# A change to a kernel

A Trainium2 kernel in raw Bass. Each change is traced through the code before it is run; then its result is given, and at the end why.

## The inputs

From the reference program:

~~~python
kernel_name = 'mk_seq_postln_d2_jaxref_r8_1aa134'
~~~

The reference program's inputs, by name, type and shape:

~~~text
L0_attn_x: float32 [4, 512, 128]
L0_attn_Wq: float32 [128, 128]
L0_attn_bq: float32 [128]
L0_attn_Wk: float32 [128, 128]
L0_attn_bk: float32 [128]
L0_attn_Wv: float32 [128, 128]
L0_attn_bv: float32 [128]
L0_attn_Wo: float32 [128, 128]
L0_attn_bo: float32 [128]
L0_attn_norm_q_w: float32 [128]
L0_attn_norm_k_w: float32 [128]
L0_ffn_w_q: float32 [128, 512]
L0_ffn_w_k: float32 [128, 512]
L0_ffn_w_gate: float32 [128, 64]
L0_ffn_value_experts: float32 [8, 8, 128, 64]
L0_ffn_output_experts: float32 [8, 8, 64, 128]
L1_attn_wq: float32 [128, 128]
L1_attn_wk: float32 [128, 128]
L1_attn_wv: float32 [128, 128]
L1_attn_wo: float32 [128, 128]
L1_attn_wg1: float32 [128, 128]
L1_attn_wg2: float32 [128, 128]
L1_attn_norm_w: float32 [128]
L1_ffn_W1: float32 [8, 128, 512]
L1_ffn_b1: float32 [8, 512]
L1_ffn_W2: float32 [8, 512, 128]
L1_ffn_b2: float32 [8, 128]
L1_ffn_Wr: float32 [128, 8]
L1_ffn_br: float32 [8]
~~~

## The kernel

This version passes the check below. Parts that the changes do not touch are left out, as marked.

~~~python
from contextlib import ExitStack
import numpy as np
import concourse.bass as bass
from concourse import mybir
F32, BF16, F32R, U32 = mybir.dt.float32, mybir.dt.bfloat16, mybir.dt.float32r, mybir.dt.uint32
ALU, ACT, AX = mybir.AluOpType, mybir.ActivationFunctionType, mybir.AxisListType
B, S, D = 4, 512, 128
P = 128
T = S // P
H0, HD = 16, 8
GROUP = 4
GROUPS = H0 // GROUP
PARTS = 3
# ... lines 14 to 19 left out
HF, FD, EF = 8, 64, 8
HE = HF * EF
# ... lines 22 to 27 stand in the diff
NEG = -3.0e38
LEVELS = 9
# ... lines 30 to 33 left out
EM, HID = 8, 512
HC = HID // P
RING = 4
# ... lines 37 to 47 stand in the diff
    ffn_done=1, ffn_link=40,
# ... lines 49 to 61 stand in the diff
    + HALF_UNITS + [1.3] * (2 * (TILES_H + OUT_LAG + 1)) + [1, 1] + [1] * LN_UNITS,
    gla=[2, 1.5, 1.5] + [0.7] * 21 + [2.6] + [0.7, 0.7, 0.7, 2.2] * LEVELS + [1, 2] + [1] * 3 + [1, 1, 1] + [1] * LN_UNITS,
# ... lines 64 to 72 stand in the diff
        order.append(turn)
        at[turn] += left[turn].pop(0)
    return order
# ... lines 76 to 92 stand in the diff
def counter(batch):
    pair, which = batch
    def at(name, n):
        if name in PER_PAIR:
            return pair * PER_PAIR[name] + n
        return pair * (2 * PER[name]) + (which * PER[name] + n)
    return at
def build(nc, ins, out, upto=4, steps=None, counts=None, NB=B):
    nc.disable_value_cache = True
    with ExitStack() as ctx:
        def sb(name, shape, dt=F32):
            return ctx.enter_context(nc.sbuf_tensor(name, shape, dt))
# ... lines 105 to 109 left out
        passed = ctx.enter_context(nc.semaphore("passed"))
        class_b_idle = ctx.enter_context(nc.semaphore("class_b_idle"))
        bank = [ctx.enter_context(nc.psum_tensor(f"bank{i}", [P, 512], F32)) for i in range(8)]
        q_scr = nc.dram_tensor("q_scr", (PARTS, HD, H0, S), BF16).ap()
        m_scr = nc.dram_tensor("m_scr", (GROUPS, PARTS, GROUP * T, P), BF16).ap()
        k_scr = nc.dram_tensor("k_scr", (PARTS, HD, H0, S), BF16).ap()
        w = {}
        loads = []
        def weight(name, shape, dt=F32):
            t = sb(name, shape, dt)
            w[name] = t
            loads.append((t, ins[name]))
        weight("cols", [P, 4])
        for name in ("wq0", "wk0", "wv0", "bv_row"):
            weight(name, [P, P])
# ... lines 125 to 131 stand in the diff
        weight("b2c", [P, EM])
        weight("wr", [P, EM])
# ... lines 134 to 143 left out
        experts = sb("experts", [P, 16 * S])
# ... lines 145 to 148 left out
        x_tok = sb("x_tok", [P, 2, T, P])
        x_chan = sb("x_chan", [P, 2, S])
# ... lines 151 to 157 left out
        m_tok = sb("m_tok", [P, H0 * T])
# ... lines 159 to 167 left out
        tiles_b = sb("tiles_b", [P, 6, S])
        probs_b = sb("probs_b", [P, RING, S])
        f_q = sb("f_q", [P, HALF, S], F32R)
        f_k = sb("f_k", [P, HALF, 2, S], F32R)
# ... lines 172 to 186 left out
        block = ctx.enter_context(nc.Block())
        @block.sync
# ... lines 189 to 200 stand in the diff
                    for t, src in loads[n_first:]:
                        sp.dma_start(t[:], src).then_inc(loaded, 16)
# ... lines 203 to 210 left out
                for c in range(PARTS):
                    dst = stack[PARTS * HD * c:PARTS * HD * (c + 1), 0].rearrange("r h s -> r (h s)")
                    src = q_scr[c].rearrange("d h s -> d (h s)").unsqueeze(0).to_broadcast([PARTS, HD, H0 * S])
# ... lines 214 to 216 left out
                sp.wait_ge(s["ones_in"], at("ones_in", 1))
                src = k_scr.rearrange("c d h s -> (c d) (h s)").unsqueeze(0).to_broadcast([PARTS, PARTS * HD, H0 * S])
                sp.dma_start(stack[0:PROD_ROWS, 1].rearrange("r h s -> r (h s)"), src).then_inc(s["stack_in"], 16)
                yield
# ... lines 221 to 226 stand in the diff
                    g, i = divmod(u, SLOTS)
                    if i == SLOTS - 1 and g < GROUPS:
                        sp.wait_ge(s["m_rows"], at("m_rows", g + 1))
                        sp.dma_start(m_scr[g].rearrange("c r p -> r c p"), m_row[:, g]).then_inc(s["m_out"], 16)
# ... lines 231 to 235 left out
                    yield
                for _ in range(2 + LN_UNITS):
# ... lines 238 to 260 stand in the diff
                sp.wait_ge(s["stored"], at("stored", 16))
                sp.sem_inc(passed, 1)
                yield
# ... lines 264 to 272 stand in the diff
        def turn_bank(first):
            return B7 if first else A1
        def class_a_free(eng, stage, batch):
            pair, which = batch
# ... lines 277 to 287 left out
        def class_b_free(eng, stage, batch):
            pair, which = batch
            if stage == "ffn":
                eng.wait_ge(s["l0_done"], counter(batch)("l0_done", 1))
# ... lines 292 to 302 stand in the diff
        def _(pool):
            pool.memset(ones[:], 1.0).then_inc(const_ready, 1)
# ... lines 305 to 312 left out
            pool.sem_inc(class_b_idle, 1)
            def l0(batch, first=False):
                at, par = counter(batch), batch[1] % 2
                class_a_free(pool, "l0", batch)
# ... lines 317 to 323 stand in the diff
                for _ in range(len(UNIT_TIMES["l0"])):
                    yield
            def ffn(batch):
                at = counter(batch)
                class_b_free(pool, "ffn", batch)
                yield from waits(1 + len(HALF_UNITS) + T * EF + 1)
                for half in range(2):
                    if half:
                        yield from waits(len(HALF_UNITS))
                    for u in range(TILES_H + OUT_LAG + 1):
                        if u < TILES_H:
                            j = TILES_H * half + u
                            pool.wait_ge(s["fst_exp"], at("fst_exp", j + 1))
                            pool.sem_inc(passed, 1)
                            pool.affine_select(out=probs_b[:, j % RING, 0:P], in_=probs_b[:, j % RING, 0:P],
                                               compare_op=ALU.is_ge, fill=0.0, base=0, pattern=[[1, P]],
                                               channel_multiplier=-1).then_inc(s["fst_cut"], 1)
                        yield
                        yield
                yield from waits(2 + LN_UNITS)
            def gla(batch):
                yield from waits(len(UNIT_TIMES["gla"]))
            def moe(batch, refill=False):
                yield from waits(len(UNIT_TIMES["moe"]))
            two_by_two(pool, NB // 2, l0, ffn, gla, moe)
        @block.tensor
        def _(pe):
            pe.wait_ge(first_loaded, 16 * n_first)
            pe.wait_ge(const_ready, POOL_CONSTS + 1)
            def mm(o, l, r, start=True, stop=True):
                return pe.matmul(o, lhsT=l, rhs=r, start=start, stop=stop, skip_group_check=True)
            def turn_tiles(dst, src):
                for t in range(T):
                    last = pe.transpose(dst[:, t * P:(t + 1) * P], src(t), w["ident"][:])
                return last
            def l0(batch, first=False):
# ... lines 360 to 366 stand in the diff
                for t in range(T):
                    last = mm(bank[A2][:, t * P:(t + 1) * P], xT[:, t * P:(t + 1) * P], w["wv0"][:])
                last.then_inc(s["proj"], 1)
# ... lines 370 to 372 left out
                    mm(bank[A0 + n][:], ones[:], tiles_a[:, 2 + n, :]).then_inc(s["msq"], 1)
# ... lines 374 to 380 left out
                pe.wait_ge(s["rs"], at("rs", 2))
                yield
                for u in range(LEAD + GROUPS * SLOTS):
                    g, i = divmod(u, SLOTS)
# ... lines 385 to 391 stand in the diff
                            pe.wait_ge(s["m_rows"], at("m_rows", g))
                        mm(bank[to][:], stack[0:PROD_ROWS, 0, h, t * P:(t + 1) * P],
# ... lines 394 to 400 left out
                    if u >= LEAD:
# ... lines 402 to 407 left out
                        if i < GROUP * T:
                            h, kt = GROUP * g + i % GROUP, i // GROUP
                            to, gone = st_bank(first, j)
# ... lines 411 to 442 left out
            def ffn(batch):
                at, par = counter(batch), batch[1] % 2
                xT = x_chan[:, par]
# ... lines 446 to 450 left out
                def mask_rows(half, u, c):
# ... lines 452 to 460 left out
                    mm(bank[mask_bank(u)][:], pick_wide[:, P * chunk:P * (chunk + 1)], gmT[:, half]).then_inc(s["mask"], 1)
                for half in range(2):
# ... lines 463 to 475 stand in the diff
                    for u in range(TILES_H):
                        i = TILES_H * half + u
                        hh, t = divmod(u, T)
                        n = (t + 1) * P
                        if u < 3:
                            pe.wait_ge(s["fp_lo"], at("fp_lo", 2 * HALF * (half + 1)))
                        else:
                            pe.wait_ge(s["fs_max"], at("fs_max", i - 2))
# ... lines 484 to 490 stand in the diff
                                            fm_parts[:, t].rearrange("p a c -> p (a c)"), ident_b[:])
                    last.then_inc(s["fm_t"], 1)
                    yield
                    pe.wait_ge(s["fm_sb"], at("fm_sb", half + 1))
                    if half == 0:
                        pe.wait_ge(s["gate_done"], at("gate_done", 1))
                        turn_tiles(bank[B5], lambda t: gm_tok[:, t].rearrange("p h a c -> p (h a c)").bitcast(F32)).then_inc(s["gm_t"], 1)
                    yield
                    if half == 0:
                        pe.wait_ge(s["ve_in"], at("ve_in", 16))
                        for i in range(T * EF):
# ... lines 502 to 504 left out
                            if i >= 3:
                                o = i - 3
                                if o % EF == 0:
                                    pe.wait_ge(s["ve_first"], at("ve_first", o // EF + 1))
                                else:
                                    pe.wait_ge(s["ve_sel"], at("ve_sel", o // EF * (EF - 1) + o % EF))
                            mm(bank[B3 + i % 3][:], xT[:, t * P:(t + 1) * P], w["ve"][:, e, :]).then_inc(s["ve"], 1)
                            yield
                        pe.wait_ge(s["vals_in"], at("vals_in", T))
                        pe.wait_ge(s["oe_in"], at("oe_in", 16))
                        yield
                    for u in range(TILES_H + OUT_LAG + 1):
                        c = HALF * PAIRS * half + u - OUT_LAG
                        if u < TILES_H:
# ... lines 519 to 527 left out
                            mm(o, pick_h[:, hh:hh + 1].to_broadcast([PAD, P]), fmT[:, kt * P:S], False, True).then_inc(s["fst"], 1)
# ... lines 529 to 534 stand in the diff
                        if OUT_LAG <= u <= TILES_H:
# ... lines 536 to 549 left out
                turn_tiles(bank[B5], lambda t: tiles_b[:, 5, t * P:(t + 1) * P]).then_inc(s["fo_t"], 1)
# ... lines 551 to 557 stand in the diff
                at, par = counter(batch), batch[1] % 2
                xT = x_chan[:, par]
                class_a_free(pe, "gla", batch)
                mm(bank[A0][:], w["gwq"][:], xT).then_inc(s["g_proj"], 1)
# ... lines 562 to 622 left out
            def moe(batch, refill=False):
                at, par = counter(batch), batch[1] % 2
                xT = x_chan[:, par]
                class_b_free(pe, "moe", batch)
                for t in range(T):
                    last = mm(bank[B5][:, t * EM:(t + 1) * EM], xT[:, t * P:(t + 1) * P], w["wr"][:])
# ... lines 629 to 636 stand in the diff
                    mm(bank[B3 + i % 2][:], w["w1"][:, i // HC, (i % HC) * P:(i % HC + 1) * P], xT).then_inc(s["w1"], 1)
                def rows(e):
                    if e == 0:
                        pe.wait_ge(s["r_sb"], at("r_sb", 1))
# ... lines 641 to 648 left out
                for i in range(EM * HC):
                    e, c = divmod(i, HC)
                    if i + 1 < EM * HC:
# ... lines 652 to 660 stand in the diff
                            last = pe.transpose(bank[B5][0:2 * EM, t * P:(t + 1) * P],
                                                r_tok[:, t].rearrange("p a c -> p (a c)").bitcast(F32), w["ident"][:])
                        last.then_inc(s["r_t"], 1)
# ... lines 664 to 675 left out
        def _(act):
# ... lines 677 to 684 left out
            def l0(batch, first=False):
                at, par = counter(batch), batch[1] % 2
                class_a_free(act, "l0", batch)
                for n in range(2):
                    act.wait_ge(s["proj"], at("proj", n + 1))
                    act.activation(tiles_a[:, n, :], bank[A0 + n][:], ACT.Identity, bias=w["cols"][:, n:n + 1]).then_inc(s["lin"], 1)
                    act.activation(tiles_a[:, 2 + n, :], bank[A0 + n][:], ACT.Square, bias=w["cols"][:, n:n + 1]).then_inc(s["lin"], 1)
                    yield
                for n in range(2):
                    act.wait_ge(s["msq"], at("msq", n + 1))
                    act.activation(tiles_a[:, 4 + n, :], bank[A0 + n][:], ACT.Ln, bias=eps[:, 0:1], scale=1.0 / D).then_inc(s["rs"], 1)
                    if n:
                        for m in range(2):
                            act.wait_ge(s["rs"], at("rs", 2))
                            act.activation(tiles_a[:, 2 + m, :], tiles_a[:, 4 + m, :], ACT.Exp, scale=-0.5).then_inc(s["rs"], 1)
                    yield
                yield from waits(6)
                if first:
                    act.wait_ge(loaded, all_loaded)
                for u in range(LEAD + GROUPS * SLOTS):
                    if u >= LEAD:
                        g, i = divmod(u - LEAD, SLOTS)
                        j = g * GROUP * T + i
                        if i < GROUP * T:
                            act.wait_ge(s["st_out"], at("st_out", j + 1))
                            if j >= RING_A:
                                act.wait_ge(s["pv"], at("pv", j - RING_A + 1))
                            act.activation(probs_a[:, j % RING_A, :], bank[st_bank(first, j)[0]][:], ACT.Exp).then_inc(s["st_exp"], 1)
                    yield
                act.wait_ge(s["at_t"], at("at_t", 1))
                act.activation(tiles_a[:, 1, :], bank[A0][:], ACT.Copy).then_inc(s["at_sb"], 1)
                yield
                yield
                yield
                rstd_rows(at, "l0", ln_a)
                yield
                yield from waits(2)
                act.wait_ge(s["l0_turn"], at("l0_turn", 1))
                act.activation(x_chan[:, par], bank[A0][:], ACT.Copy).then_inc(s["l0_done"], 1)
                yield
            def ffn(batch):
                at, par = counter(batch), batch[1] % 2
                class_b_free(act, "ffn", batch)
                act.wait_ge(s["gate_p"], at("gate_p", 1))
# ... lines 729 to 742 stand in the diff
                    if half == 0:
                        act.wait_ge(s["gm_t"], at("gm_t", 1))
                        for k in range(2):
                            act.activation(gmT[0:2 * GH, k], bank[B5][2 * GH * k:2 * GH * (k + 1), :], ACT.Copy).then_inc(s["gm_sb"], 1)
                    yield
                    if half == 0:
                        for i in range(T * EF):
                            if i % EF == 0:
                                t = i // EF
                                act.wait_ge(s["ve"], at("ve", i + 1))
                                act.activation(vals[:, t, :, 0:FD], bank[B3 + i % 3][:].rearrange("p (h k) -> p h k", h=HF),
                                               ACT.Copy).then_inc(s["ve_first"], 1)
                            yield
                        yield
                    for u in range(TILES_H + OUT_LAG + 1):
                        if u < TILES_H:
                            kt = u % T
                            j, n = TILES_H * half + u, S - kt * P
# ... lines 761 to 783 left out
                rstd_rows(at, "ffn", ln_b)
# ... lines 785 to 791 stand in the diff
                g_ = lambda i: gla_tiles[:, i]
# ... lines 793 to 831 left out
            def moe(batch, refill=False):
                at, par = counter(batch), batch[1] % 2
                class_b_free(act, "moe", batch)
                yield
                def relu(i):
                    act.wait_ge(s["w1"], at("w1", i + 1))
                    if i >= RING:
                        act.wait_ge(s["w2"], at("w2", i - RING + 1))
                    act.activation(probs_b[:, i % RING, :], bank[B3 + i % 2][:], ACT.Relu, bias=w["b1c"][:, i:i + 1]).then_inc(s["relu_a"], 1)
                def out_bias(e):
# ... lines 842 to 848 stand in the diff
                act.activation(rt[:, 1], rt[:, 0], ACT.Exp).then_inc(s["r_e"], 1)
# ... lines 850 to 863 stand in the diff
                yield
                yield
                yield
                rstd_rows(at, "moe", ln_b)
                yield
                yield from waits(3)
            two_by_two(act, NB // 2, l0, ffn, gla, moe)
        @block.vector
        def _(dve):
# ... lines 873 to 883 left out
            def chain_of(at, stage):
                links = [0]
                def link(i):
                    links[0] += 1
                    i.then_inc(s[stage + "_link"], 1)
                    dve.wait_ge(s[stage + "_link"], at(stage + "_link", links[0]))
                def close():
                    dve.sem_inc(s[stage + "_link"], PER[stage + "_link"] - links[0])
                return link, close
# ... lines 893 to 916 left out
            def l0(batch, first=False):
# ... lines 918 to 937 left out
                    dve.tensor_tensor(parts[:, n, 2, :], rest_, parts[:, n, 1, :], ALU.subtract).then_inc(s["qk_split"], 1)
                if first:
                    make_constants()
                yield from waits(5)
                for u in range(LEAD + GROUPS * SLOTS):
                    g, i = divmod(u, SLOTS)
# ... lines 944 to 950 stand in the diff
                        link(dve.tensor_scalar(m_row[:, g, 0, :], src, -1.0, None, ALU.mult))
# ... lines 952 to 978 left out
            def ffn(batch):
                at, par = counter(batch), batch[1] % 2
                link, close = chain_of(at, "ffn")
# ... lines 982 to 989 left out
                gate_steps = [
# ... lines 991 to 998 left out
                    lambda: dve.tensor_tensor(part(1), gsrc, part(0).bitcast(F32), ALU.subtract).then_inc(s["gate_done"], 1),
                ]
# ... lines 1001 to 1020 stand in the diff
                        h, t = divmod(i, T)
# ... lines 1022 to 1029 left out
                    dve.wait_ge(s["fs_max"], at("fs_max", TILES_H * (half + 1)))
                    m = fm_tok[:, :, HALF * half:HALF * (half + 1)]
                    link(dve.tensor_scalar(fm_parts[:, :, 0, :], m, -1.0, None, ALU.mult))
# ... lines 1033 to 1038 stand in the diff
                    if half == 0:
                        for i in range(T * EF):
# ... lines 1041 to 1045 left out
                            else:
                                dve.wait_ge(s["ve"], at("ve", i + 1))
                                dve.sem_inc(passed, 1)
                                dve.copy_predicated(v, oh[:, heads, e].bitcast(U32).unsqueeze(2).to_broadcast([P, HF, FD]),
                                                    bank[B3 + i % 3][:].rearrange("p (h k) -> p h k", h=HF)).then_inc(s["ve_sel"], 1)
                                dve.wait_ge(s["ve_sel"], at("ve_sel", t * (EF - 1) + e))
                            if e == EF - 1:
                                dve.tensor_tensor(v, v, gsm[:, 0, heads].unsqueeze(2).to_broadcast([P, HF, FD]), ALU.mult).then_inc(s["vals_in"], 1)
                            yield
                        yield
                    for u in range(TILES_H + OUT_LAG + 1):
                        yield
                        if u % T == 2 and T < u <= TILES_H + T:
                            h = HALF * half + u // T - 1
                            dve.wait_ge(s["f_rec"], at("f_rec", h + 1))
# ... lines 1061 to 1063 left out
                        if OUT_LAG <= u < TILES_H + OUT_LAG:
# ... lines 1065 to 1071 left out
                            dve.tensor_tensor(tiles_b[:, c % 2, :], bank[mask_bank(u)][:], tiles_b[:, 3 + h % 2, :], ALU.mult).then_inc(s["g_in"], 1)
                        yield
                yield
                yield
                dve.wait_ge(s["fo_t"], at("fo_t", 1))
                flat = x.rearrange("p t d -> p (t d)")
                link(dve.tensor_tensor(flat, bank[B5][:], flat, ALU.add))
                yield from layer_norm(at, link, "ffn", ln_b, x, x)
                close()
                yield
                yield from waits(2)
            def gla(batch):
                at, par = counter(batch), batch[1] % 2
                link, close = chain_of(at, "gla")
# ... lines 1086 to 1186 left out
            def moe(batch, refill=False):
# ... lines 1188 to 1203 left out
                dve.tensor_tensor(r(0), r(2), by_tile(rt1[:, 0, :]), ALU.subtract).then_inc(s["r_m"], 1)
# ... lines 1205 to 1223 left out
                    dve.tensor_tensor(r_tok[:, :, 1, :], r(0), r_tok[:, :, 0, :].bitcast(F32), ALU.subtract).then_inc(s["r_done"], 1)
                    yield
                def weigh_expert(e):
                    dve.wait_ge(s["oe_b"], at("oe_b", e + 1))
                    dve.wait_ge(s["rb"], at("rb", e + 1))
                    to = tiles_b[:, 2, :] if e == 0 else tiles_b[:, 3, :]
# ... lines 1230 to 1235 left out
                        else:
                            total.then_inc(s["moe_acc"], 1)
# ... lines 1238 to 1244 stand in the diff
                        next(routing)
                    if c == 1 and e:
# ... lines 1247 to 1262 left out
def waits(n):
    for _ in range(n):
        yield
# ... lines 1266 to 1291 left out
def laid_out(i):
    C = np.ascontiguousarray
# ... lines 1294 to 1299 left out
    a["bv_row"], a["bo_row"] = row(i["L0_attn_bv"]), row(i["L0_attn_bo"])
    a["cols"] = C(np.stack([i["L0_attn_bq"], i["L0_attn_bk"], i["L0_attn_norm_q_w"], i["L0_attn_norm_k_w"]], axis=1))
# ... lines 1302 to 1310 stand in the diff
    a["oe"] = C(oe.transpose(1, 3, 2, 0, 4).reshape(P, HF * PAIRS, D))
    a["w1"] = C(i["L1_ffn_W1"].transpose(1, 0, 2))
# ... lines 1313 to 1318 left out
def kernel(**inputs):
# ... lines 1320 to 1323 left out
    ins = {n: nc.dram_tensor(n + "_in", a.shape, mybir.dt.from_np(a.dtype), kind="ExternalInput").ap() for n, a in arrays.items()}
# ... lines 1325 to 1328 left out
~~~

## The check

Each version is built for the chip and then run in the instruction-level simulator with its race detector on. The run must end, and the outputs must be finite and agree with the reference within bounds. A version can fail by a data race, a semaphore race, a deadlock, NaN or inf, wrong values, a read of memory that it has not written, or a refusal by the build. The simulator fills memory that was never written with NaN and refuses most reads of bytes that still belong to an earlier tile. The race detector takes semaphore waits and drains, with what follows from them, as order. Queue order serves between TensorE's matmuls and transposes, except in the row-tile case below; on another engine it does not order a compute instruction's write after an earlier compute instruction's read, whatever the distance. It also counts as data races, when nothing orders them, two engines on one PSUM bank and 32-partition quadrant, reads included; two matmuls from different row tiles of one tiling mode into one bank and quadrant; and two Pool instructions in which different Q7 cores both read or both write the same 16 partitions, the cores being counted from each operand's start partition. A wait on an engine's compute instruction covers its earlier compute instructions. Most reads of SBUF or PSUM bytes last written under another tensor's name are refused, padding included.

## Change 1, to the kernel above

~~~diff
--- before.py
+++ after.py
@@ -22,6 +22,8 @@
 HALF = HF // 2
 GH = HALF * EF
 TILES_H = HALF * T
+PROJ = [("q", 0), ("k", 0), ("k", 1), ("q", 2), ("k", 2), ("k", 3)]
+TAKEN = [2, 3, 4, 6, 7, 8]
 PAD = 96
 PAIRS = EF // 2
 OUT_LAG = 8
@@ -37,11 +39,11 @@
 A0, A1, A2 = 0, 1, 2
 B3, B4, B5, B6, B7 = 3, 4, 5, 6, 7
 PER = dict(
-    ones_in=1, x_in=32, xb=1, proj=3, proj_v=1, lin=4, msq=2, rs=4, qk_split=2, q_scr_out=48, k_scr_out=48, stack_in=16 * 4,
+    ones_in=1, chan_in=16, tok_in=16, xb=1, proj=3, proj_v=1, lin=4, msq=2, rs=4, qk_split=2, q_scr_out=48, k_scr_out=48, stack_in=16 * 4,
     vaug=4, s_out=H0 * T, s_max=H0 * T, m_t=GROUPS, m_rows=GROUPS, m_out=GROUPS * 16, m_in0=16, m_in1=16, m_in2=16,
     m_in3=16, st_out=H0 * T, st_exp=H0 * T, pv=H0 * T, o_sb=GROUPS, o_t=GROUPS, o_norm=GROUPS, at_t=1, at_sb=1,
     attn_y=1, l0_var=1, l0_rs=2, l0_out=1, l0_turn=1, l0_done=1, l0_link=44,
-    fp=2 * HF, fp_hi=2 * HF, fp_lo=2 * HF, gate_p=1, gate_e=1, gate_done=1, gm_t=1, gm_sb=2,
+    fp=2 * len(PROJ), fp_hi=2 * HF, fp_lo=2 * HF, gate_p=1, gate_e=1, gate_done=1, gm_t=1, gm_sb=2,
     fs=HF * T, fs_max=HF * T, fm_cut=2, fm_t=2, fm_sb=2, ve=T * EF, ve_first=T, ve_sel=T * (EF - 1), vals_in=T,
     vals_one=1, fst=HF * T, fst_exp=HF * T, fst_cut=HF * T, fpv=HF * T, f_ln=HF, f_rec=HF, fo_lo=HF, fo_hi=HF,
     mask=HF * PAIRS, g_in=HF * PAIRS, oe=HF * PAIRS, fo_sb=1, fo_t=1, ffn_var=1, ffn_rs=2, ffn_out=1, ffn_turn=1,
@@ -49,13 +51,13 @@
     g_proj=4, g_exp=2, g_ln=2, g_sig=2, g_v=1, g_h1=1, lv_in=LEVELS + 1, lv_mm=LEVELS + 1, lv_out=LEVELS + 1, g_o=1,
     gg_p=1, gg_e=3, gn=1, gn_t=1, gn_sb=1, gla_p=1, gla_var=2, gla_rs=4, gla_out=2, gla_turn=1, gla_done=1,
     gla_link=80,
-    r_p=1, r_m=1, r_e=1, r_done=1, r_t=1, r_sb=1, w1=EM * HC, relu_a=EM * HC // 2, relu_v=EM * HC // 2,
+    r_p=1, r_m=1, r_e=1, r_done=1, r_t=1, r_sb=1, w1=EM * HC, relu_a=EM * (HC - 1), relu_v=EM,
     w2=EM * HC, rb=EM, oe_b=EM, moe_mul=EM, moe_acc=1, mo_t=1, moe_var=1, moe_rs=2, moe_done=1, moe_link=40,
     stored=16,
 )
 PER_PAIR = dict(ve_in=16, oe_in=16, w1_in=16, w2_in=16)
 LN_UNITS = 5
-HALF_UNITS = [0.9] * (2 * HALF) + [0.5] + [0.7] * TILES_H + [1.5, 1, 1.5]
+HALF_UNITS = [0.9] * len(PROJ) + [0.5] + [0.7] * TILES_H + [1, 1, 1, 1.5]
 UNIT_TIMES = dict(
     l0=[2, 2, 2, 3, 3, 3, 3, 3, 5, 1] + [0.7] * LEAD + [1.2] * (GROUPS * SLOTS) + [2, 2] + [1] * LN_UNITS,
     ffn=[1] + HALF_UNITS + [0.95] * (T * EF) + [1] + [1.3] * (2 * (TILES_H + OUT_LAG + 1))
@@ -64,9 +66,9 @@
     moe=[1, 1, 1] + [1.0] * (2 * EM * HC) + [1, 1, 1] + [1] * LN_UNITS,
 )
 A_FIRST = 0.95
-def unit_order(a, b):
+def unit_order(a, b, b_begun, b_kept):
     order, at = [], dict(a=0.0, b=0.0)
-    left = dict(a=list(UNIT_TIMES[a]), b=list(UNIT_TIMES[b]))
+    left = dict(a=list(UNIT_TIMES[a]), b=list(UNIT_TIMES[b])[b_begun:len(UNIT_TIMES[b]) - b_kept])
     total = {n: sum(u) for n, u in left.items()}
     while left["a"] or left["b"]:
         turn = "a" if left["a"] and (not left["b"] or at["a"] / total["a"] * A_FIRST <= at["b"] / total["b"]) else "b"
@@ -76,17 +78,23 @@
 def alone(name, stage):
     units = sum(1 for _ in stage)
     assert units == len(UNIT_TIMES[name]), (name, units, len(UNIT_TIMES[name]))
-def side_by_side(name_a, stage_a, name_b, stage_b):
-    for turn in unit_order(name_a, name_b):
+def side_by_side(name_a, stage_a, name_b, stage_b, tail=None, keep_tail=False):
+    begun = LN_UNITS if tail else 0
+    for _ in range(begun):
+        next(tail)
+        next(stage_b)
+    for turn in unit_order(name_a, name_b, begun, LN_UNITS if keep_tail else 0):
         next(stage_a if turn == "a" else stage_b)
-    for name, stage in ((name_a, stage_a), (name_b, stage_b)):
+    over = [(name_a, stage_a)] if keep_tail else [(name_a, stage_a), (name_b, stage_b)]
+    for name, stage in over:
         assert next(stage, None) is None, name
+    return stage_b
 def two_by_two(eng, pairs, l0, ffn, gla, moe):
     alone("l0", l0((0, 0), first=True))
     with eng.Fori(0, pairs) as p:
-        side_by_side("l0", l0((p, 1)), "ffn", ffn((p, 0)))
-        side_by_side("gla", gla((p, 0)), "ffn", ffn((p, 1)))
-        side_by_side("gla", gla((p, 1)), "moe", moe((p, 0)))
+        tail = side_by_side("l0", l0((p, 1)), "ffn", ffn((p, 0)), keep_tail=True)
+        tail = side_by_side("gla", gla((p, 0)), "ffn", ffn((p, 1)), tail, keep_tail=True)
+        side_by_side("gla", gla((p, 1)), "moe", moe((p, 0)), tail)
         with eng.If(p < pairs - 1):
             side_by_side("l0", l0((0, 2)), "moe", moe((0, 1), refill=True))
     alone("moe", moe((pairs - 1, 1)))
@@ -125,7 +133,7 @@
         n_first = len(loads)
         for name in ("ident", "wo0", "bo_row", "gwq", "gwk", "gwv", "gwg1", "gwg2", "gwo", "gn_row"):
             weight(name, [P, P])
-        weight("fwq", [P, HF, P])
+        weight("fwq", [P, HF * FD])
         weight("fwk", [P, HF, P])
         weight("fgate", [P, HE])
         weight("b1c", [P, EM * HC])
@@ -189,12 +197,14 @@
         def _(sp):
             def number(batch):
                 return batch[0] * 2 + batch[1]
+            def load_channels(b):
+                sp.dma_start(x_chan[:, b % 2], ins["xT"][b]).then_inc(s["chan_in"], 16)
             def l0(batch, first=False):
                 at, par, b = counter(batch), batch[1] % 2, number(batch)
-                src = ins["xT"][bass.ds(b, 1)].rearrange("o p n -> (o p) n")
-                sp.dma_start(x_chan[:, par], src).then_inc(s["x_in"], 16)
+                if first:
+                    load_channels(0)
                 src = ins["x"][bass.ds(b, 1)].rearrange("o (t p) d -> p (o t) d", p=P)
-                sp.dma_start(x_tok[:, par], src).then_inc(s["x_in"], 16)
+                sp.dma_start(x_tok[:, par], src).then_inc(s["tok_in"], 16)
                 if first:
                     for t, src in loads[:n_first]:
                         sp.dma_start(t[:], src).then_inc(first_loaded, 16)
@@ -221,6 +231,7 @@
                 if first:
                     sp.dma_start(experts[:, 0:8 * S], ins["ve"].rearrange("p e n -> p (e n)")).then_inc(s["ve_in"], 16)
                     sp.dma_start(experts[:, 8 * S:], ins["oe"].rearrange("p c n -> p (c n)")).then_inc(s["oe_in"], 16)
+                    load_channels(1)
                 for _ in range(2):
                     yield
                 for u in range(GROUPS * SLOTS + LEAD):
@@ -238,23 +249,34 @@
                     yield
             def ffn(batch):
                 at = counter(batch)
-                for u in range(len(UNIT_TIMES["ffn"])):
-                    if u == len(UNIT_TIMES["ffn"]) - 4 and batch[1]:
-                        sp.wait_ge(s["oe"], at("oe", HF * PAIRS))
-                        sp.dma_start(experts[:, 0:8 * S], ins["w1"].rearrange("p e n -> p (e n)")).then_inc(s["w1_in"], 16)
-                        sp.dma_start(experts[:, 8 * S:], ins["w2"].rearrange("p c n -> p (c n)")).then_inc(s["w2_in"], 16)
-                    yield
+                valued = 1 + len(HALF_UNITS) + T * EF
+                yield from waits(valued)
+                if batch[1]:
+                    sp.wait_ge(s["ve"], at("ve", T * EF))
+                    sp.dma_start(experts[:, 0:8 * S], ins["w1"].rearrange("p e n -> p (e n)")).then_inc(s["w1_in"], 16)
+                yield from waits(len(UNIT_TIMES["ffn"]) - valued - LN_UNITS - 2)
+                if batch[1]:
+                    sp.wait_ge(s["oe"], at("oe", HF * PAIRS))
+                    sp.dma_start(experts[:, 8 * S:], ins["w2"].rearrange("p c n -> p (c n)")).then_inc(s["w2_in"], 16)
+                yield from waits(2 + LN_UNITS)
             def gla(batch):
                 for _ in range(len(UNIT_TIMES["gla"])):
                     yield
             def moe(batch, refill=False):
                 at, par, b = counter(batch), batch[1] % 2, number(batch)
-                for u in range(len(UNIT_TIMES["moe"]) - 1):
-                    if refill and u == len(UNIT_TIMES["moe"]) - 4:
-                        sp.wait_ge(s["w2"], at("w2", EM * HC))
-                        sp.dma_start(experts[:, 0:8 * S], ins["ve"].rearrange("p e n -> p (e n)")).then_inc(s["ve_in"], 16)
-                        sp.dma_start(experts[:, 8 * S:], ins["oe"].rearrange("p c n -> p (c n)")).then_inc(s["oe_in"], 16)
-                    yield
+                tail = 3 + LN_UNITS
+                yield from waits(len(UNIT_TIMES["moe"]) - tail)
+                sp.wait_ge(s["w1"], at("w1", EM * HC))
+                sp.sem_inc(passed, 1)
+                if refill:
+                    load_channels(batch[1] + 2)
+                    sp.wait_ge(s["w2"], at("w2", EM * HC))
+                    sp.dma_start(experts[:, 0:8 * S], ins["ve"].rearrange("p e n -> p (e n)")).then_inc(s["ve_in"], 16)
+                    sp.dma_start(experts[:, 8 * S:], ins["oe"].rearrange("p c n -> p (c n)")).then_inc(s["oe_in"], 16)
+                elif batch[1] == 0:
+                    with sp.If(batch[0] < NB // 2 - 1):
+                        load_channels(2)
+                yield from waits(tail - 1)
                 sp.wait_ge(s["moe_done"], at("moe_done", 1))
                 dst = out[bass.ds(b, 1)].rearrange("o (t p) d -> p (o t) d", p=P)
                 sp.dma_start(dst, x_tok[:, par]).then_inc(s["stored"], 16)
@@ -264,9 +286,11 @@
             two_by_two(sp, NB // 2, l0, ffn, gla, moe)
         def mask_bank(u):
             return B5 if u > TILES_H and (u - TILES_H) % 2 else B3
-        def s_bank(first, u, n):
+        def s_bank(batch, first, u, n):
             if first:
                 return B3 + n % 3, n - 2
+            if batch[1] == 2:
+                return (A0, B7)[n % 2], n - 1
             return (A0 + n % 2, n - 1) if u < LEAD - 1 else (A0, n)
         def st_bank(first, j):
             return ((A1, B6)[j % 2], j - 1) if first else (A1, j)
@@ -292,11 +316,11 @@
                 if which == 0:
                     eng.wait_ge(class_b_idle, pair + 1)
                 else:
-                    eng.wait_ge(s["ffn_done"], counter((pair, 0))("ffn_done", 1))
+                    eng.wait_ge(s["ffn_var"], counter((pair, 0))("ffn_var", 1))
             else:
                 eng.wait_ge(s["gla_done"], counter(batch)("gla_done", 1))
                 if which == 0:
-                    eng.wait_ge(s["ffn_done"], counter((pair, 1))("ffn_done", 1))
+                    eng.wait_ge(s["ffn_var"], counter((pair, 1))("ffn_var", 1))
                 else:
                     eng.wait_ge(s["moe_done"], counter((pair, 0))("moe_done", 1))
         @block.gpsimd
@@ -317,7 +341,7 @@
                 pool.sem_inc(passed, 1)
                 pool.memset(stack[64:STACK_ROWS, 1], 1.0).then_inc(s["ones_in"], 1)
                 pool.wait_ge(s["ones_in"], at("ones_in", 1))
-                pool.wait_ge(s["x_in"], at("x_in", 32))
+                pool.wait_ge(s["tok_in"], at("tok_in", 16))
                 if first:
                     pool.wait_ge(loaded, all_loaded)
                 pool.tensor_tensor(x_tok[:, par], x_tok[:, par], w["bo_row"][:].unsqueeze(1).to_broadcast([P, T, P]), ALU.add).then_inc(s["xb"], 1)
@@ -360,7 +384,7 @@
                 at, par = counter(batch), batch[1] % 2
                 xT = x_chan[:, par]
                 class_a_free(pe, "l0", batch)
-                pe.wait_ge(s["x_in"], at("x_in", 32))
+                pe.wait_ge(s["chan_in"], at("chan_in", 16))
                 mm(bank[A0][:], w["wq0"][:], xT).then_inc(s["proj"], 1)
                 mm(bank[A1][:], w["wk0"][:], xT).then_inc(s["proj"], 1)
                 yield
@@ -385,7 +409,7 @@
                     if g < GROUPS and i < GROUP * T:
                         n = g * GROUP * T + i
                         h, t = divmod(n, T)
-                        to, gone = s_bank(first, u, n)
+                        to, gone = s_bank(batch, first, u, n)
                         if gone > 0:
                             pe.wait_ge(s["s_max"], at("s_max", gone))
                         if i == 0 and g and not first:
@@ -463,13 +487,13 @@
                     if half:
                         pe.wait_ge(s["g_in"], at("g_in", HALF * PAIRS))
                         pe.wait_ge(s["fo_lo"], at("fo_lo", HALF))
-                    for i in range(2 * HALF):
-                        n = 2 * HALF * half + i
+                    for i, (what, h) in enumerate(PROJ):
                         if i >= 3:
-                            pe.wait_ge(s["fp_lo"], at("fp_lo", n - 2))
-                        elif n == 2:
+                            pe.wait_ge(s["fp_lo"], at("fp_lo", 2 * HALF * half + TAKEN[i - 3]))
+                        elif i == 2 and half == 0:
                             pe.wait_ge(s["gate_e"], at("gate_e", 1))
-                        mm(bank[B3 + i % 3][:], (w["fwk"] if i % 2 else w["fwq"])[:, HALF * half + i // 2, :],
+                        h += HALF * half
+                        mm(bank[B3 + i % 3][:], w["fwk"][:, h, :] if what == "k" else w["fwq"][:, h * FD:(h + 2) * FD],
                            xT).then_inc(s["fp"], 1)
                         yield
                     yield
@@ -484,7 +508,7 @@
                         mm(bank[B3 + u % 3][:, 0:n], f_q[:, hh, t * P:n], f_k[:, hh, 0, 0:n], True, False)
                         mm(bank[B3 + u % 3][:, 0:n], f_q[:, hh, t * P:n], f_k[:, hh, 1, 0:n], False, True).then_inc(s["fs"], 1)
                         yield
-                    yield
+                    yield from waits(2)
                     pe.wait_ge(s["fm_cut"], at("fm_cut", half + 1))
                     for t in range(T):
                         last = pe.transpose(bank[B5][:].bitcast(BF16)[0:PARTS * HALF, t * P:(t + 1) * P],
@@ -529,6 +553,8 @@
                         if u > TILES_H:
                             mask_rows(half, u, c)
                         if u > OUT_LAG:
+                            if c == 1 and batch[1] == 1:
+                                pe.wait_ge(s["ffn_done"], counter((batch[0], 0))("ffn_done", 1))
                             pe.wait_ge(s["g_in"], at("g_in", c))
                             mm(bank[B7][:], w["oe"][:, c - 1, :], tiles_b[:, (c - 1) % 2, :], c == 1, c == HF * PAIRS).then_inc(s["oe"], 1)
                         yield
@@ -551,7 +577,7 @@
                 yield
                 yield from waits(3)
                 pe.wait_ge(s["ffn_out"], at("ffn_out", 1))
-                turn_tiles(bank[B3], lambda t: x_tok[:, par, t, :]).then_inc(s["ffn_turn"], 1)
+                turn_tiles(bank[B7], lambda t: x_tok[:, par, t, :]).then_inc(s["ffn_turn"], 1)
                 yield
                 yield
             def gla(batch):
@@ -629,8 +655,8 @@
                 last.then_inc(s["r_p"], 1)
                 yield
                 def relu_done(i):
-                    name = "relu_v" if i % 2 else "relu_a"
-                    return s[name], at(name, i // 2 + 1)
+                    e, c = divmod(i, HC)
+                    return (s["relu_v"], at("relu_v", e + 1)) if c == HC - 1 else (s["relu_a"], at("relu_a", (HC - 1) * e + c + 1))
                 def up(i):
                     if i >= 2:
                         pe.wait_ge(*relu_done(i - 2))
@@ -652,9 +678,9 @@
                         up(i + 1)
                     yield
                     pe.wait_ge(*relu_done(i))
-                    if c == 0 and e >= 2:
-                        pe.wait_ge(s["oe_b"], at("oe_b", e - 1))
-                    mm(bank[B6 + e % 2][:], w["w2"][:, i, :], probs_b[:, i % RING, :], c == 0, c == HC - 1).then_inc(s["w2"], 1)
+                    if c == 0 and e:
+                        pe.wait_ge(s["oe_b"], at("oe_b", e))
+                    mm(bank[B6][:], w["w2"][:, i, :], probs_b[:, i % RING, :], c == 0, c == HC - 1).then_inc(s["w2"], 1)
                     if i == 3:
                         pe.wait_ge(s["r_done"], at("r_done", 1))
                         for t in range(T):
@@ -729,14 +755,17 @@
                 act.activation(gs[:, 0, :], bank[B5][:, 0:T * HE], ACT.Exp, scale=-1.0).then_inc(s["gate_e"], 1)
                 yield
                 for half in range(2):
-                    for i in range(2 * HALF):
-                        act.wait_ge(s["fp"], at("fp", 2 * HALF * half + i + 1))
-                        if i % 2 == 0:
-                            act.activation(f_q[:, i // 2], bank[B3 + i % 3][:], ACT.Copy, scale=float(FD) ** -0.5).then_inc(s["fp_hi"], 1)
+                    for i, (what, h) in enumerate(PROJ):
+                        act.wait_ge(s["fp"], at("fp", len(PROJ) * half + i + 1))
+                        if what == "q":
+                            for k in range(2):
+                                rows = slice(FD * k, FD * (k + 1))
+                                act.activation(f_q[rows, h + k], bank[B3 + i % 3][rows, :], ACT.Copy,
+                                               scale=float(FD) ** -0.5).then_inc(s["fp_hi"], 1)
                         else:
-                            act.activation(f_k[:, i // 2, 0], bank[B3 + i % 3][:], ACT.Copy).then_inc(s["fp_hi"], 1)
-                        yield
-                    yield from waits(1 + TILES_H + 1)
+                            act.activation(f_k[:, h, 0], bank[B3 + i % 3][:], ACT.Copy).then_inc(s["fp_hi"], 1)
+                        yield
+                    yield from waits(1 + TILES_H + 2)
                     act.wait_ge(s["fm_t"], at("fm_t", half + 1))
                     act.activation(fmT[0:PARTS * HALF, :], bank[B5][:].bitcast(BF16)[0:PARTS * HALF, 0:S], ACT.Copy).then_inc(s["fm_sb"], 1)
                     yield
@@ -785,7 +814,7 @@
                 yield
                 yield from waits(2)
                 act.wait_ge(s["ffn_turn"], at("ffn_turn", 1))
-                act.activation(x_chan[:, par], bank[B3][:], ACT.Copy).then_inc(s["ffn_done"], 1)
+                act.activation(x_chan[:, par], bank[B7][:], ACT.Copy).then_inc(s["ffn_done"], 1)
                 yield
             def gla(batch):
                 at, par = counter(batch), batch[1] % 2
@@ -842,7 +871,7 @@
                     act.wait_ge(s["w2"], at("w2", HC * (e + 1)))
                     if e >= 2:
                         act.wait_ge(s["moe_mul"], at("moe_mul", e - 1))
-                    act.activation(tiles_b[:, e % 2, :], bank[B6 + e % 2][:], ACT.Identity, bias=w["b2c"][:, e:e + 1]).then_inc(s["oe_b"], 1)
+                    act.activation(tiles_b[:, e % 2, :], bank[B6][:], ACT.Identity, bias=w["b2c"][:, e:e + 1]).then_inc(s["oe_b"], 1)
                 relu(0)
                 yield
                 act.wait_ge(s["r_m"], at("r_m", 1))
@@ -850,14 +879,14 @@
                 yield
                 for i in range(EM * HC):
                     e, c = divmod(i, HC)
-                    if (i + 1) % 2 == 0 and i + 1 < EM * HC:
+                    if c == 0 and e:
+                        out_bias(e - 1)
+                    if (i + 1) % HC != HC - 1 and i + 1 < EM * HC:
                         relu(i + 1)
                     yield
                     if i == 3:
                         act.wait_ge(s["r_t"], at("r_t", 1))
                         act.activation(rT[0:2 * EM, :], bank[B5][0:2 * EM, :], ACT.Copy).then_inc(s["r_sb"], 1)
-                    if c == 0 and e:
-                        out_bias(e - 1)
                     yield
                 out_bias(EM - 1)
                 yield
@@ -944,7 +973,7 @@
                     if g < GROUPS and i < GROUP * T:
                         n = g * GROUP * T + i
                         dve.wait_ge(s["s_out"], at("s_out", n + 1))
-                        dve.tensor_reduce(m_tok[:, n:n + 1], bank[s_bank(first, u, n)[0]][:], AX.X, ALU.max).then_inc(s["s_max"], 1)
+                        dve.tensor_reduce(m_tok[:, n:n + 1], bank[s_bank(batch, first, u, n)[0]][:], AX.X, ALU.max).then_inc(s["s_max"], 1)
                     elif g < GROUPS and i == GROUP * T:
                         dve.wait_ge(s["m_t"], at("m_t", g + 1))
                         src, k = bank[A0][0:GROUP * T, 0:P], GROUP * T
@@ -1001,20 +1030,21 @@
                 link(dve.tensor_scalar(gs[:, 1, :], gs[:, 0, :], 1.0, None, ALU.add))
                 yield
                 for half in range(2):
-                    for i in range(2 * HALF + 1):
+                    for i in range(len(PROJ) + 1):
                         if i:
-                            n = 2 * HALF * half + i
-                            j = i - 1
-                            dve.wait_ge(s["fp_hi"], at("fp_hi", n))
-                            if j % 2 == 0:
-                                hi = f_q[FD:P, j // 2]
-                                dve.scalar_tensor_tensor(hi, bank[B3 + j % 3][FD:P, :], float(FD) ** -0.5, hi.bitcast(F32),
-                                                         ALU.mult, ALU.subtract).then_inc(s["fp_lo"], 1)
+                            what, h = PROJ[i - 1]
+                            src = bank[B3 + (i - 1) % 3]
+                            dve.wait_ge(s["fp_hi"], at("fp_hi", 2 * HALF * half + TAKEN[i - 1]))
+                            if what == "q":
+                                for k in range(2):
+                                    rows, other = slice(FD * k, FD * (k + 1)), slice(FD * (1 - k), FD * (2 - k))
+                                    dve.scalar_tensor_tensor(f_q[other, h + k], src[rows, :], float(FD) ** -0.5,
+                                                             f_q[rows, h + k].bitcast(F32), ALU.mult, ALU.subtract).then_inc(s["fp_lo"], 1)
                             else:
-                                dve.tensor_tensor(f_k[:, j // 2, 1], bank[B3 + j % 3][:], f_k[:, j // 2, 0].bitcast(F32),
-                                                  ALU.subtract).then_inc(s["fp_lo"], 1)
+                                dve.tensor_tensor(f_k[:, h, 1], src[:], f_k[:, h, 0].bitcast(F32), ALU.subtract).then_inc(s["fp_lo"], 1)
                         if half == 0:
-                            gate_steps[i]()
+                            for step in gate_steps[2 * i:2 * i + 2]:
+                                step()
                         yield
                     for u in range(TILES_H):
                         i = TILES_H * half + u
@@ -1033,6 +1063,7 @@
                     link(dve.scalar_tensor_tensor(fm_rest[:], m, -1.0, fm_parts[:, :, 0, :], ALU.mult, ALU.subtract))
                     link(dve.tensor_copy(fm_parts[:, :, 1, :], fm_rest[:]))
                     dve.tensor_tensor(fm_parts[:, :, 2, :], fm_rest[:], fm_parts[:, :, 1, :], ALU.subtract).then_inc(s["fm_cut"], 1)
+                    yield
                     yield
                     yield
                     yield
@@ -1238,7 +1269,7 @@
                 routing = route()
                 for i in range(EM * HC):
                     e, c = divmod(i, HC)
-                    if (i + 1) % 2:
+                    if (i + 1) % HC == HC - 1:
                         relu(i + 1)
                     yield
                     if i < 3:
@@ -1302,9 +1333,8 @@
     for n, m in (("gwq", "wq"), ("gwk", "wk"), ("gwv", "wv"), ("gwo", "wo"), ("gwg1", "wg1"), ("gwg2", "wg2")):
         a[n] = i[f"L1_attn_{m}"]
     a["gn_row"] = row(i["L1_attn_norm_w"])
-    for n, m in (("fwq", "w_q"), ("fwk", "w_k")):
-        m = i[f"L0_ffn_{m}"].reshape(D, HF, 1, FD)
-        a[n] = C(np.broadcast_to(m, (D, HF, 2, FD)).reshape(D, HF, 2 * FD))
+    a["fwq"] = i["L0_ffn_w_q"]
+    a["fwk"] = C(np.broadcast_to(i["L0_ffn_w_k"].reshape(D, HF, 1, FD), (D, HF, 2, FD)).reshape(D, HF, 2 * FD))
     a["fgate"] = i["L0_ffn_w_gate"]
     a["ve"] = C(i["L0_ffn_value_experts"].transpose(2, 0, 1, 3).reshape(D, EF, HF * FD))
     oe = i["L0_ffn_output_experts"].reshape(PAIRS, 2, HF, FD, D)
~~~

### Trace

1. The hunks in order.
- Constants: `PROJ` (6 entries) and `TAKEN = [2,3,4,6,7,8]`.
- `PER`: `x_in` splits into `chan_in=16, tok_in=16`; `fp=12`; `relu_a=24, relu_v=8`; `HALF_UNITS` is reshaped. `ffn_link=40` stands.
- `unit_order` and `side_by_side`: the last `LN_UNITS` = 5 units of an ffn stage are kept and alternated with the first 5 units of the next stage.
- Weights: `fwq` becomes [P, 512].
- SP: `load_channels`, split w1/w2 loads, early x_chan reloads.
- `s_bank`: batch (0,2) uses A0/B7.
- `class_b_free`: `ffn_var` replaces `ffn_done`.
- Pool waits on `tok_in`, PE on `chan_in`.
- PE: projection order, `oe` guarded by `ffn_done`, ffn turn moves to B7, moe `w2` only in B6, new `relu_done`.
- ACT and DVE follow suit; `gate_steps` run two a trip.

2. Unit counts. `HALF_UNITS` has 6+1+16+4 = 27 entries. PE: 6+1+16, then `waits(2)` and two yields, 27. ACT: 6 + (1+16+2) + 2 = 27. DVE: 7 + 16 + 4 = 27, given one yield per score tile. SP ffn: 60 + (len-60-7) + 7 = len. SP moe: (75-8) + 7 + 1 = 75. These close.

3. Projections. ACT and DVE each raise `fp_hi`/`fp_lo` by two for a "q" entry and one for a "k": 2, 3, 4, 6, 7, 8, which is `TAKEN`. PE entry 3 reuses B3 after `fp_lo` ≥ 2, entry 4 reuses B4 after 3, entry 5 reuses B5 after 4. In half 1 each value grows by 8, ending at 16 = `fp_lo`. `fwq[:, h*FD:(h+2)*FD]` puts head h on rows 0:64 and h+1 on rows 64:128. For h+1 the high part lies in rows 64:128 and the low part in 0:64; both halves of `f_k` hold the same key, so the sum is unchanged. The `scalar_tensor_tensor` reads one PSUM and one SBUF input, both from the same partition start. It closes.

4. `gate_steps`: original lines 990 to 1000 leave at most nine one-line entries, and the old loop indexed 0 to 8. Slices for i = 0..6 reach 14, so all nine run. It closes.

5. Bank B7. Can `oe` of ffn (p,1) overwrite the turn of ffn (p,0)? At c = 1 PE waits on `ffn_done` of (p,0), whose ACT instruction reads B7. For l0 (0,2), tile n waits `s_max` ≥ n-1, so tile n-2 in the same bank is reduced. The printed moe lines no longer touch B7; left-out lines 641 to 648 and 664 to 675 are not decided here.

6. moe relu order. `relu_a` counts three per expert and `relu_v` one: 24 + 8 = 32, and i = 4e+c maps to 3e+c+1 or e+1. B6 is rewritten for expert e only after `oe_b` ≥ e. ACT issues `out_bias(e-1)` at c = 0, before `relu(i+1)`; it waits `w2` ≥ 4e, already issued by PE. No cycle shows.

7. `chan_in`. `load_channels(1)` follows SP's first-stage stores of projected data, hence PE's wait for 16. Loads 2 and 3 follow `w1` of the last reader of that half. PE's l0 (0,2) begins with the wait for 48, ahead of the last `w1` of moe (0,1). Ordered.

8. `tok_in`. Could the load for batch 1 meet Pool's wait for 16? Only Pool now waits on it, after raising `ones_in`. SP's printed waits before l0 (0,1) are `ones_in` and `m_rows`, neither printed as following that Pool wait. The old PE wait on `x_in` ≥ 32 covered both loads. Lines 203 to 210, 231 to 235 and the DVE's 918 to 937 are left out, so a semaphore race is possible but not shown.

9. The kept tail on DVE. After the last loop the ffn stage runs `yield`, `yield`, then `dve.wait_ge(s["fo_t"], ...)`, `link(...)`, `yield from layer_norm(...)`, `close()`, `yield`, `yield from waits(2)`. The unit list ends with 2 + 5 units, so the first two yields are the `[1, 1]`, and the tail's five are two yields in `layer_norm`, one after `close()`, and two waits. `close()` is therefore emitted in tail unit 3.

10. What comes between? The second pair has `tail` = ffn (p,0) and `stage_b` = ffn (p,1), with `next(tail)`, `next(stage_b)` five times. DVE emission is: tail unit 1 (residual link and the start of the norm), then the whole first unit of ffn (p,1). That unit is the single `[1]` entry, and its only yield follows `link(dve.tensor_scalar(gs[:, 1, :], gs[:, 0, :], 1.0, None, ALU.add))`. So this link is emitted two tail units before `close()` of (p,0).

11. The values, at p = 0. Both stages use `s["ffn_link"]`. `counter((0,0))` bases at 0 and `counter((0,1))` at 1*40. Let L be the links ffn (0,0) has made after tail unit 1. The new link increments the semaphore to L+1 and then executes `dve.wait_ge(s["ffn_link"], at("ffn_link", 1))`, which is a wait for 41. `close()` exists precisely to bring the count up to 40 and has not been emitted: it stands later on the same DVE queue.

12. Could L already be 40? The wait would need that, with nothing left for the norm or `close()` to add. Visible links are one for the gate, up to eight in gate steps, a few per half and one residual; the left-out lines could add more, but 40 is shared with `moe_link` as a round allowance that `close()` fills up. No other engine increments `ffn_link` in the printed code. The DVE queue is strict FIFO, as the Trainium skill's PSUM page states, so the tail's remaining increments cannot pass the blocked wait.

13. Does anything upstream release it? ACT's tail can compute `ffn_rs` and ACT can supply `gate_e`, but `ffn_out` is due from DVE. PE then waits on `ffn_out` and ACT on `ffn_turn`, so every engine stops behind DVE. The tail of ffn (p,1) with moe does not repeat this, because `moe_link` is a separate semaphore.

14. Weighing. The `ffn_link` wait for 41 behind its own future increments is met on every schedule at the first ffn-to-ffn hand-over. The `tok_in` order is a possible semaphore race that rests on left-out lines. The forecast is a hang on DVE with the other engines waiting behind it.

Verdict before the run: it deadlocks (chance of passing: 5 in 100).

### Result

The version deadlocked.

~~~text
DeadlockException: Deadlock detected!
simulate(): machine quiescent with 15 timeline(s) still parked — deadlock:
  Core 0: DVE waits for an instruction of its own.
  The program has branches, so an instruction said to be still to come may never run.
  Core 0: DVE is stuck at I-12899 (Reciprocal, kernel.py:1020): ffn_link (Sem174) is 21 and must be >= 41. DVE I-10784 (TensorScalarPtr, kernel.py:1030) adds 1 on each pass of its loop, and DVE is stuck in that loop at I-12899; 41 more instructions would add to it.
  Core 0: SP is stuck at I-216 (DMACopy, kernel.py:256): ve (Sem151) is 32 and must be >= 64. PE I-1491 (Matmult, kernel.py:378) adds 1 on each pass of its loop, and PE is stuck in that loop at I-4051; 63 more instructions would add to it.
  Core 0: PL is stuck at I-594 (EventSemaphore, just before kernel.py:362): fst_exp 
~~~

## Trying a fix

Steps 9 to 12 found this fault. DVE's own line holds `ffn_link` at 21 and asks for 41; SP's `ve` 32 against 64 is a follower, and the message is cut in Pool's line. Norm links get a counter of their own, with `ffn_link` filled at the start of the kept tail.

~~~diff
--- before.py
+++ after.py
@@ -48,5 +48,5 @@
     vals_one=1, fst=HF * T, fst_exp=HF * T, fst_cut=HF * T, fpv=HF * T, f_ln=HF, f_rec=HF, fo_lo=HF, fo_hi=HF,
     mask=HF * PAIRS, g_in=HF * PAIRS, oe=HF * PAIRS, fo_sb=1, fo_t=1, ffn_var=1, ffn_rs=2, ffn_out=1, ffn_turn=1,
-    ffn_done=1, ffn_link=40,
+    ffn_done=1, ffn_link=40, ffn_norm_link=40,
     g_proj=4, g_exp=2, g_ln=2, g_sig=2, g_v=1, g_h1=1, lv_in=LEVELS + 1, lv_mm=LEVELS + 1, lv_out=LEVELS + 1, g_o=1,
     gg_p=1, gg_e=3, gn=1, gn_t=1, gn_sb=1, gla_p=1, gla_var=2, gla_rs=4, gla_out=2, gla_turn=1, gla_done=1,
@@ -1105,4 +1105,6 @@
                 yield
                 yield
+                close()
+                link, close = chain_of(at, "ffn_norm")
                 dve.wait_ge(s["fo_t"], at("fo_t", 1))
                 flat = x.rearrange("p t d -> p (t d)")
~~~

`ffn_link` reaches 40 in tail unit 1, before the next ffn adds its first link and waits for 41. `ffn_norm_link` opens in that unit and closes in unit 3, long before the other batch's norm. One semaphore is added; that the left-out set is built from `PER` is likely. The main risk is a second fault hidden by the hang: the `tok_in` order of step 8, or a scratch tile shared by tail and head. Chance of passing: 62 in 100.

The patched version passed the check.

The run confirms that the patched version ends without a deadlock, a race or wrong values; it was not run on a chip. The patch cures the fault: the head's count is filled before the other batch asks for it. It keeps the whole overlap and gives up one semaphore. A link counter for each batch of the pair would be another place to mend. The forecast's remark on how the semaphores are built guesses at left-out lines, and says so.

## Why change 1 failed

The deciding rule comes from the code: a wait whose count needs a padding increment can pass only if that increment is not behind it on the same queue. The Trainium skill's PSUM page calls VectorE's queue strict FIFO. Before the change a stage ran to its end, `close()` included, before the next ffn began. A chip would hang too (not run).

The trace in hindsight. The verdict before the run was right. Step 13 errs in one detail: by the printed unit order ACT stops before its `ffn_turn` wait (tail unit 5), at the latest at the `fp` wait for the third `PROJ` entry (unit 4 of ffn (0,1)), which PE issues only after its `ffn_out` wait; the halt behind DVE is the same. Steps 9 to 12 decided it. Step 13's claim that PE waits on `ffn_out` is not in the message as printed.

Steps 5, 7 and 8 rest partly on left-out lines. Step 8's `tok_in` doubt named a possible second fault. The patch leaves those lines alone and the patched version passed with the race detector on, so the check finds no race there; which left-out line gives the order is not shown.

To carry over. When a change interleaves the tail of one stage with the start of the next, check each semaphore whose count is padded at the stage's end: if it is emitted on the queue that waits, it must come before the first wait whose count needs it.
